# A change to a kernel

A Trainium2 kernel in Tile for eight cores. Each change is traced through the code before it is run; then its result is given, and at the end why.

## The inputs

From the reference program:

~~~python
kernel_name = 'mk_prb_d2_jaxref_r8_631ba5'
~~~

The reference program's inputs, by name, type and shape, before any split over the cores:

~~~text
L0_attn_x: bfloat16 [2, 1024, 128]
L0_attn_Wq: bfloat16 [128, 128]
L0_attn_bq: bfloat16 [128]
L0_attn_Wk: bfloat16 [128, 128]
L0_attn_bk: bfloat16 [128]
L0_attn_Wv: bfloat16 [128, 128]
L0_attn_bv: bfloat16 [128]
L0_attn_Wo: bfloat16 [128, 128]
L0_attn_bo: bfloat16 [128]
L0_ffn_Wr: bfloat16 [8, 128]
L0_ffn_W1: bfloat16 [8, 128, 512]
L0_ffn_b1: bfloat16 [8, 512]
L0_ffn_W2: bfloat16 [8, 512, 128]
L0_ffn_b2: bfloat16 [8, 128]
L1_attn_Wq: bfloat16 [1024, 128]
L1_attn_Wk: bfloat16 [256, 128]
L1_attn_Wv: bfloat16 [256, 128]
L1_attn_Wo: bfloat16 [128, 1024]
L1_ffn_W_in: bfloat16 [2040, 128]
L1_ffn_b_in: bfloat16 [2040]
L1_ffn_W_out: bfloat16 [128, 2040]
~~~

## The kernel

This version passes the check below. Parts that the changes do not touch are left out, as marked.

~~~python
import math
from contextlib import ExitStack
import numpy as np
from concourse import bass, mybir
F32 = mybir.dt.float32
BF = mybir.dt.bfloat16
I16 = mybir.dt.int16
U16 = mybir.dt.uint16
U8 = mybir.dt.uint8
A = mybir.AluOpType
AF = mybir.ActivationFunctionType
AX = mybir.AxisListType
ds = bass.ds
GRP = [list(range(8))]
HS = ("core_b", "hbm")
NCOUNT = 5
ASET = "natural_log_exp_and_others"
WAVES = [(7, 0), (6, 1), (5, 2), (4, 3)]
POS = {0: 0, 1: 1, 6: 2, 7: 3, 2: 0, 3: 1, 4: 2, 5: 3}
ORDER = [
    ("A", 0), ("M",), ("C", 0, 0), ("F1",), ("A", 1), ("F2", 0), ("C", 0, 1), ("C", 1, 0), ("F2", 1),
    ("C", 0, 2), ("C", 1, 1), ("A", 2), ("F0",), ("C", 0, 3), ("C", 1, 2), ("C", 0, 4), ("C", 1, 3), ("A", 3), ("X", 0),
    ("C", 1, 4), ("C", 2, 0), ("P", 0, (0, 1, 2, 3)), ("X", 1), ("F3", 0), ("F3", 1), ("C", 3, 0), ("P", 1, (0, 2)),
    ("C", 2, 1), ("EA",), ("C", 3, 1), ("C", 2, 2), ("C", 3, 2), ("C", 2, 3), ("C", 3, 3), ("C", 2, 4),
    ("C", 3, 4), ("X", 2), ("P", 2, (0, 2)), ("X", 3), ("P", 3, (0, 2)), ("EB",),
]
CT = 60.0
BITS = 128.0 / math.log(2.0)
SHIFT = 20.0
def input_shard_spec():
    return {
        "L0_attn_x": ("core_a", None, None),
        "L0_attn_Wq": (HS, None),
        "L0_attn_Wk": (HS, None),
        "L0_attn_Wv": (HS, None),
# ... lines 36 to 42 left out
    }
def _norm_ppf(p):
    lo, hi = -8.0, 8.0
    for _ in range(80):
        m = 0.5 * (lo + hi)
        if 0.5 * (1.0 + math.erf(m / math.sqrt(2.0))) < p:
            lo = m
        else:
            hi = m
    return 0.5 * (lo + hi)
def _tables():
    S, DH = 1024, 64
# ... lines 55 to 59 left out
    zt = np.zeros((128, 4, 4, 8), np.float32)
# ... lines 61 to 74 left out
def kernel(tc, ins, outs):
    nc = tc.nc
    V, S, G, T, SY = nc.vector, nc.scalar, nc.gpsimd, nc.tensor, nc.sync
# ... lines 78 to 83 left out
    with ExitStack() as st:
        cp = st.enter_context(tc.tile_pool(name="cp", bufs=1))
        ps0 = ExitStack()
        lp = ps0.enter_context(tc.tile_pool(name="lp", bufs=1))
        wk0 = ps0.enter_context(tc.tile_pool(name="wk0", bufs=2))
        ps = ps0.enter_context(tc.tile_pool(name="ps", bufs=1, space=bass.MemoryType.PSUM))
        def big(name="big"):
            return ps.tile([128, 1024], F32, name=name, tag="big", bufs=2)
        def cntp(name="cnt"):
            return ps.tile([128, 512], F32, name=name, tag="cnt", bufs=2)
        def tpp(name="tp"):
            return ps.tile([128, 8, 128], BF, name=name, tag="tp", bufs=1)
        def pvp(name="pv"):
            return ps.tile([128, 512], F32, name=name, tag="pv", bufs=1)
        man = st.enter_context(tc.manual_schedule(engines={mybir.EngineType.Activation}))
        S.preload_act_table_set(ASET)
        pid = nc.partition_id()
        bb = pid // 4
        jj = pid % 4
        x = ins["L0_attn_x"]
        xb = lp.tile([128, 10, 128], BF, name="xb")
        SY.dma_start(out=xb[:, 0:8, :], in_=x[0].rearrange("(n p) d -> p n d", p=128))
        SY.dma_start(out=xb[:, 8:10, :], in_=x[0, ds(jj * 256, 256), :].rearrange("(n p) d -> p n d", p=128))
        wqkv = lp.tile([96, 128], BF, name="wqkv")
        S.dma_start(out=wqkv[0:32], in_=ins["L0_attn_Wq"][:, :])
        S.dma_start(out=wqkv[32:64], in_=ins["L0_attn_Wk"][:, :])
        S.dma_start(out=wqkv[64:96], in_=ins["L0_attn_Wv"][:, :])
        brow = lp.tile([1, 3, 128], BF, name="brow")
        V.memset(brow[:], 0.0)
        for n, nm in enumerate(("bq", "bk")):
# ... lines 114 to 117 left out
        S.dma_start(out=brow[:, 2, 0:32], in_=ins["L0_attn_bv"][:].rearrange("(o e) -> o e", o=1))
        ident = cp.tile([128, 128], BF, name="ident")
        G.dma_start(out=ident[:], in_=id_d[:, :])
        tri = cp.tile([128, 128], BF, name="tri")
        G.dma_start(out=tri[:], in_=tri_d[:, :])
        wr = lp.tile([8, 128], BF, name="wr")
        SY.dma_start(out=wr[:], in_=ins["L0_ffn_Wr"][:, :])
        b2 = lp.tile([9, 128], BF, name="b2")
        SY.dma_start(out=b2[0:8], in_=ins["L0_ffn_b2"][:, :])
        SY.dma_start(out=b2[8:9], in_=ins["L0_attn_bo"][:].rearrange("(o d) -> o d", o=1))
        b1 = lp.tile([8, 512], BF, name="b1")
        SY.dma_start(out=b1[:], in_=ins["L0_ffn_b1"][:, :])
        w1 = lp.tile([128, 8, 512], BF, name="w1")
        w2 = lp.tile([128, 8, 4, 128], BF, name="w2")
# ... lines 132 to 137 left out
        wo0 = lp.tile([128, 128], BF, name="wo0")
        SY.dma_start(out=wo0[:], in_=ins["L0_attn_Wo"][:, :])
        wq1 = lp.tile([128, 2, 128], BF, name="wq1")
        SY.dma_start(out=wq1[:], in_=ins["L1_attn_Wq"][:, :].rearrange("(c p) d -> p c d", p=128))
        wkv1 = lp.tile([128, 128], BF, name="wkv1")
        SY.dma_start(out=wkv1[0:64], in_=ins["L1_attn_Wk"][:, :])
        SY.dma_start(out=wkv1[64:128], in_=ins["L1_attn_Wv"][:, :])
        wo1 = lp.tile([128, 256], BF, name="wo1")
        SY.dma_start(out=wo1[:], in_=ins["L1_attn_Wo"][:, :])
        cs = cp.tile([128, 2, 1024], BF, name="cs")
        G.dma_start(out=cs[:], in_=cs_d[:, :, :])
        zt = cp.tile([128, 4, 4, 8], F32, name="zt")
        SY.dma_start(out=zt[:], in_=zt_d[:, :, :, :])
        win = lp.tile([128, 16, 128], BF, name="win")
        SY.dma_start(out=win[:, 0:15, :], in_=ins["L1_ffn_W_in"][0:1920, :].rearrange("(n p) d -> p n d", p=128))
        SY.dma_start(out=win[0:120, 15, :], in_=ins["L1_ffn_W_in"][1920:2040, :])
        bin_ = cp.tile([1, 2040], BF, name="bin")
        SY.dma_start(out=bin_[:], in_=ins["L1_ffn_b_in"][:].rearrange("(o d) -> o d", o=1))
        wout = cp.tile([128, 2040], BF, name="wout")
        SY.dma_start(out=wout[:], in_=ins["L1_ffn_W_out"][:, :])
        gm = cp.tile([128, 8, 2, 129], BF, name="gm")
        G.memset(gm[:], 0.0)
        for i in range(8):
            G.tensor_copy(gm[0:64, i, 0, 65:129], ident[0:64, 0:64])
            G.tensor_copy(gm[64:128, i, 1, 65:129], ident[64:128, 64:128])
        kTm = lp.tile([128, 4, 1024], BF, name="kTm")
        G.memset(kTm[:], 0.0)
        ones = cp.tile([1, 512], BF, name="ones")
        V.memset(ones[:], 1.0)
        epsb = cp.tile([128, 1], F32, name="epsb")
        V.memset(epsb[:], 1e-5)
        shb = cp.tile([128, 1], F32, name="shb")
        V.memset(shb[:], -SHIFT)
        def ln_stats(srcs, n, tag):
            mv = (cp if tag == "1" else lp).tile([128, n, 2], F32, name="mv" + tag)
            for k, s in enumerate(srcs):
                bs = wk0.tile([128, 6], F32, name="bs" + tag, tag="bs", bufs=4)
                V.bn_stats(bs[:], s)
                V.bn_aggr(mv[:, k, :], bs[:])
            rstd = (cp if tag == "1" else lp).tile([128, n], F32, name="rstd" + tag)
            S.activation(rstd[:], mv[:, :, 1], AF.Ln, bias=epsb[:])
            S.activation(rstd[:], rstd[:], AF.Exp, scale=-0.5)
            return mv, rstd
        mv0, rs0 = ln_stats([xb[:, k, :] for k in range(8)], 8, "0")
        mvo0 = lp.tile([128, 2, 2], F32, name="mvo0")
        rso0 = lp.tile([128, 2], F32, name="rso0")
        V.tensor_copy(mvo0[:], mv0[:, ds(jj * 2, 2), :])
        V.tensor_copy(rso0[:], rs0[:, ds(jj * 2, 2)])
        xn = lp.tile([128, 8, 128], BF, name="xn")
        for k in range(8):
            V.tensor_scalar(xn[:, k, :], xb[:, k, :], mv0[:, k, 0:1], rs0[:, k : k + 1], A.subtract, A.mult)
        xnT = lp.tile([128, 1024], BF, name="xnT")
        tp = tpp()
        for k in range(8):
            T.transpose(tp[:, k, :], xn[:, k, :], ident[:])
        V.tensor_copy(xnT[:], tp[:].rearrange("p a b -> p (a b)"))
        def hilo(dst_f, dst_hl, src, mv, rs, k0):
            for k in range(2):
                V.tensor_scalar(dst_f[:, k, :], src(k), mv(k), rs(k), A.subtract, A.mult)
            V.tensor_copy(dst_hl[:, 0], dst_f[:])
            V.tensor_tensor(dst_hl[:, 1], dst_f[:], dst_hl[:, 0], A.subtract)
        xof = lp.tile([128, 2, 128], F32, name="xof")
        xohl = lp.tile([128, 2, 2, 128], BF, name="xohl")
        hilo(xof, xohl, lambda k: xb[:, 8 + k, :], lambda k: mvo0[:, k, 0:1], lambda k: rso0[:, k : k + 1], 0)
        xoT = lp.tile([128, 2, 256], BF, name="xoT")
        tp = tpp()
        for v in range(2):
            for k in range(2):
                T.transpose(tp[:, 2 * v + k, :], xohl[:, v, k, :], ident[:])
        V.tensor_copy(xoT[:].rearrange("p v t -> p (v t)"), tp[:, 0:4, :].rearrange("p a b -> p (a b)"))
        wpad = lp.tile([128, 2, 128], BF, name="wpad")
        V.memset(wpad[:], 0.0)
        wvT = lp.tile([128, 32], BF, name="wvT")
        tp = tpp()
        T.transpose(tp[:, 0, 0:96], wqkv[:], ident[0:96, 0:96])
        for n in range(2):
# ... lines 214 to 218 left out
        qkT = lp.tile([128, 2, 1024], BF, name="qkT")
        bcol = lp.tile([128, 2], F32, name="bcol")
        bvb = lp.tile([128, 32], F32, name="bvb")
        pb = cntp("pb")
        for n in range(2):
            T.matmul(pb[:, n : n + 1], brow[:, n, :], ones[:, 0:1], start=True, stop=True)
        T.matmul(pb[:, 64:96], ones[:, 0:128], brow[:, 2, 0:32], start=True, stop=True)
        V.tensor_copy(bcol[:], pb[:, 0:2])
        V.tensor_copy(bvb[:], pb[:, 64:96])
        for n in range(2):
            pq = big()
            for c in range(2):
                o = pq[:, 512 * c : 512 * c + 512]
                T.matmul(o, wpad[:, n, :], xnT[:, 512 * c : 512 * c + 512], start=True, stop=True)
            for c in range(2):
                cl = slice(512 * c, 512 * c + 512)
                if n == 0:
                    V.tensor_scalar(qkT[:, n, cl], pq[:, cl], bcol[:, 0:1], None, A.add)
# ... lines 237 to 241 left out
        vaug = lp.tile([128, 8, 4, 9], BF, name="vaug")
# ... lines 243 to 247 left out
        V.tensor_tensor(
            vaug[:, :, :, 0:8],
            pvv[:, 0:256].rearrange("p (n h e) -> p n h e", h=4, e=8),
            bvb[:].rearrange("p (h e) -> p h e", e=8).unsqueeze(1).broadcast_to([128, 8, 4, 8]),
            A.add,
        )
        mine = lp.tile([128, 512], BF, name="mine")
        wrT = lp.tile([128, 8], BF, name="wrT")
        tp = tpp()
        T.transpose(tp[:, 0, 0:8], wr[:], ident[0:8, 0:8])
        V.tensor_copy(wrT[:], tp[:, 0, 0:8])
        lg = cntp()
        for k in range(2):
            for v in range(2):
                T.matmul(lg[:, 8 * k : 8 * k + 8], xoT[:, v, 128 * k : 128 * k + 128], wrT[:], start=(v == 0), stop=(v == 1))
        comb = lp.tile([128, 2, 8], F32, name="comb")
        combb = lp.tile([128, 2, 8], BF, name="combb")
        for k in range(2):
            m8 = wk0.tile([128, 8], F32, name="m8", tag="m8")
            V.max(m8[:], lg[:, 8 * k : 8 * k + 8])
            nm = wk0.tile([128, 1], F32, name="nm", tag="nm")
            V.tensor_scalar(nm[:], m8[:, 0:1], -1.0, None, A.mult)
            ex = wk0.tile([128, 8], F32, name="ex", tag="ex")
            sm = wk0.tile([128, 1], F32, name="sm", tag="sm")
            S.activation(ex[:], lg[:, 8 * k : 8 * k + 8], AF.Exp, bias=nm[:], accum_out=sm[:])
            V.reciprocal(sm[:], sm[:])
            mk = wk0.tile([128, 8], F32, name="mk", tag="mk")
            V.tensor_scalar(mk[:], lg[:, 8 * k : 8 * k + 8], m8[:, 1:2], sm[:], A.is_ge, A.mult)
            V.tensor_tensor(comb[:, k, :], mk[:], ex[:], A.mult)
            V.tensor_copy(combb[:, k, :], comb[:, k, :])
        tp = tpp()
        cT = lp.tile([9, 256], BF, name="cT")
        V.memset(cT[:], 1.0)
        for k in range(2):
            T.transpose(tp[0:8, k, :], combb[:, k, :], ident[:])
        V.tensor_copy(cT[0:8, :], tp[0:8, 0:2, :].rearrange("p a b -> p (a b)"))
        b1T = lp.tile([128, 4, 8], F32, name="b1T")
        tp = tpp()
        for m in range(4):
            T.transpose(tp[:, m, 0:8], b1[:, 128 * m : 128 * m + 128], ident[0:8, 0:8])
        V.tensor_copy(b1T[:], tp[:, 0:4, 0:8])
        att = lp.tile([128, 4, 8, 8], BF, name="att")
        for h in range(4):
            hp = slice(32 * h, 32 * h + 8)
            pts = []
            for j in range(8):
                n = 1024 - 128 * j
                sp = big("sT")
                for c in range(0, n, 512):
                    w = min(512, n - c)
                    T.matmul(
                        sp[:, c : c + w],
                        kTm[:, h, 128 * j : 128 * j + 128],
                        qkT[:, 0, 128 * j + c : 128 * j + c + w],
                        start=True,
                        stop=True,
                    )
                pt = wk0.tile([128, n], BF, name="pt%d" % j, tag="pt%d" % j)
                S.activation(pt[:], sp[:, 0:n], AF.Exp, scale=1.0 / math.sqrt(8.0))
                G.tensor_tensor(pt[:, 0:128], pt[:, 0:128], tri[:], A.mult)
                pts.append(pt)
            pv = pvp()
            for i in range(8):
                for j in range(i + 1):
                    T.matmul(
                        pv[:, 9 * i : 9 * i + 9],
                        pts[j][:, 128 * (i - j) : 128 * (i - j) + 128],
                        vaug[:, j, h, :],
                        start=(j == 0),
# ... lines 317 to 319 left out
            rec = wk0.tile([128, 8, 1], F32, name="rec0", tag="rec0")
            V.reciprocal(rec[:], pvr[:, :, 8:9])
            V.tensor_tensor(
                mine[:, 0:256].rearrange("p (i h e) -> p i h e", h=4, e=8)[:, :, h, :],
                pvr[:, :, 0:8],
                rec[:].broadcast_to([128, 8, 8]),
                A.mult,
            )
        wo0T = cp.tile([128, 128], BF, name="wo0T")
        wq1T = cp.tile([128, 256], BF, name="wq1T")
        wq1R = cp.tile([128, 256], BF, name="wq1R")
        wk1T = cp.tile([128, 128], BF, name="wk1T")
        wk1R = cp.tile([128, 128], BF, name="wk1R")
        wv1T = cp.tile([128, 64], BF, name="wv1T")
        wo1T = cp.tile([128, 2, 128], BF, name="wo1T")
        tp = tpp()
# ... lines 336 to 355 left out
        yacc = lp.tile([128, 2, 128], F32, name="yacc")
        py = cntp()
# ... lines 358 to 360 left out
        for e in range(8):
# ... lines 362 to 365 left out
            hT = wk0.tile([128, 4, 256], BF, name="hT", tag="hT")
# ... lines 367 to 384 left out
        every = lp.tile([128, 8, 512], BF, name="every")
# ... lines 386 to 389 left out
        winT = cp.tile([128, 16, 128], BF, name="winT")
        woutT = cp.tile([128, 16, 128], BF, name="woutT")
# ... lines 392 to 402 left out
        att4 = lp.tile([128, 8, 4, 32], BF, name="att4")
        moe4 = lp.tile([128, 4, 2, 128], BF, name="moe4")
# ... lines 405 to 409 left out
        attT = lp.tile([128, 8, 128], BF, name="attT")
        tp = tpp()
# ... lines 412 to 421 left out
        for k in range(8):
            T.matmul(x1p[:, 128 * k : 128 * k + 128], attT[:, k, :], wo0T[:], start=False, stop=True, skip_group_check=True)
        x1 = x1p[:].rearrange("p (k d) -> p k d", d=128)
        mv1, rs1 = ln_stats([x1[:, k, :] for k in range(8)], 8, "1")
        xn1 = lp.tile([128, 8, 128], BF, name="xn1")
        for k in range(8):
            V.tensor_scalar(xn1[:, k, :], x1[:, k, :], mv1[:, k, 0:1], rs1[:, k : k + 1], A.subtract, A.mult)
        x1o = cp.tile([128, 2, 128], F32, name="x1o")
        V.tensor_copy(x1o[:], x1[:, ds(jj * 2, 2), :])
        mvo1 = cp.tile([128, 2, 2], F32, name="mvo1")
        rso1 = cp.tile([128, 2], F32, name="rso1")
        V.tensor_copy(mvo1[:], mv1[:, ds(jj * 2, 2), :])
        V.tensor_copy(rso1[:], rs1[:, ds(jj * 2, 2)])
        xn1T = cp.tile([128, 1024], BF, name="xn1T")
        tp = tpp()
# ... lines 437 to 440 left out
        l1 = st.enter_context(tc.tile_pool(name="l1", bufs=1))
        wk = st.enter_context(tc.tile_pool(name="wk", bufs=2))
        ps = st.enter_context(tc.tile_pool(name="ps1", bufs=1, space=bass.MemoryType.PSUM))
        def sps(name="s1"):
            return ps.tile([128, 512], F32, name=name, tag="s1", bufs=2)
        def cntp(name="cnt"):
            return ps.tile([128, 512], F32, name=name, tag="cnt1", bufs=2)
        def tpp(name="tp"):
            return ps.tile([128, 8, 128], BF, name=name, tag="tp1", bufs=2)
        def pvp(name="pv"):
            return ps.tile([128, 512], F32, name=name, tag="pv1", bufs=2)
        qT = l1.tile([128, 2, 1024], BF, name="qT")
        kT = l1.tile([128, 1024], BF, name="kT")
# ... lines 454 to 457 left out
        ):
            for c in range(2):
                cl = slice(512 * c, 512 * c + 512)
                parts = []
                for n, w in enumerate((wa, wb)):
                    p = sps("proj")
                    T.matmul(p[:], w, xn1T[:, cl], start=True, stop=True)
                    pe = wk.tile([128, 512], BF, name="ropee", tag="ropee", bufs=2)
                    S.copy(pe[:], p[:])
                    r = wk.tile([128, 512], BF, name="ropep", tag="ropep", bufs=4)
# ... lines 468 to 470 left out
        v1 = l1.tile([128, 8, 65], BF, name="v1")
# ... lines 472 to 476 left out
        TT_ = l1.tile([128, 4, 2, 8], F32, name="TT_")
        TL_ = l1.tile([128, 4, 2, 8], F32, name="TL_")
        TH_ = l1.tile([128, 4, 2, 8], F32, name="TH_")
        def moments():
            ktok = l1.tile([128, 8, 129], BF, name="ktok")
# ... lines 482 to 486 left out
            for i0, i1 in ((4, 8), (0, 4)):
                pg = pvp("pg")
                for i in range(i0, i1):
                    o = pg[:, 65 * (i - i0) : 65 * (i - i0) + 65]
                    for j in range(i + 1):
                        T.matmul(o, ktok[:, j, 0:128], ktok[:, j, 64:129], start=(j == 0), stop=(j == i))
                for t in range(2):
                    hp = slice(64 * t, 64 * t + 64)
                    V.tensor_copy(gm[hp, i0:i1, t, 0:65], pg[hp, 0 : 65 * (i1 - i0)].rearrange("p (i e) -> p i e", e=65))
            m2 = l1.tile([128, 4, 8], F32, name="m2")
            mu = l1.tile([128, 4, 8], F32, name="mu")
            pm = pvp("pm")
            pmr = pm[:, 0:32].rearrange("p (w t) -> p w t", w=4)
            for w in range(4):
                for g, i in enumerate(WAVES[w]):
                    pz = cntp("pz")
                    for u in range(2):
                        ql = qT[:, u, 128 * i : 128 * i + 128]
                        T.matmul(pz[:, 256 * u : 256 * u + 256].rearrange("p (t e) -> p t e", t=2)[:, :, 0:64], ql, gm[:, i, :, 0:64], start=True, stop=True, skip_group_check=True)
                        T.matmul(pz[:, 256 * u : 256 * u + 256].rearrange("p (t e) -> p t e", t=2)[:, :, 64:128], ql, gm[:, i, :, 65:129], start=True, stop=True, skip_group_check=True)
                        T.matmul(pmr[:, w, 4 * g + 2 * u : 4 * g + 2 * u + 2], ql, gm[:, i, :, 64], start=True, stop=True, skip_group_check=True)
                    pzr = pz[:].rearrange("p (h t e) -> p h t e", t=2, e=64)
                    zq = wk.tile([128, 4, 64], F32, name="zq", tag="zq")
                    S.copy(zq[:], pzr[:, :, 1, :])
                    zz = wk.tile([128, 4, 64], F32, name="zz", tag="zz")
                    V.tensor_tensor(zz[:], pzr[:, :, 0, :], zq[:], A.mult)
                    V.tensor_reduce(m2[:, w, 4 * g : 4 * g + 4], zz[:], AX.X, A.add)
            V.tensor_tensor(mu[:], pmr, zt[:, :, 2, :], A.mult)
            V.tensor_tensor(m2[:], m2[:], zt[:, :, 2, :], A.mult)
            mm = l1.tile([128, 4, 8], F32, name="mm")
            V.tensor_tensor(mm[:], mu[:], mu[:], A.mult)
            V.tensor_tensor(m2[:], m2[:], mm[:], A.subtract)
            V.tensor_scalar(m2[:], m2[:], 1e-12, None, A.max)
            S.activation(m2[:], m2[:], AF.Ln)
            S.activation(m2[:], m2[:], AF.Exp, scale=0.5)
            V.tensor_scalar(mu[:], mu[:], BITS, 16256.0 - 5.5 - SHIFT * BITS, A.mult, A.add)
            V.tensor_tensor(mm[:], m2[:], zt[:, :, 0, :], A.mult)
            V.tensor_tensor(TT_[:, :, 0, :], mm[:], mu[:], A.add)
# ... lines 525 to 529 left out
        iot = l1.tile([128, 9], F32, name="iot")
        for r in range(9):
            G.memset(iot[:, r : r + 1], float(r))
        negm = l1.tile([128, 128], BF, name="negm")
        G.tensor_scalar(negm[:], tri[:], -1.0, 3.0e30, A.add, A.mult)
        sA = l1.tile([128, 6, 128], BF, name="sA")
        sB = l1.tile([128, 4, 128], BF, name="sB")
        W = []
        for w in range(4):
            d = {}
            d["TL"], d["TH"], d["TT"] = TL_[:, w], TH_[:, w], TT_[:, w]
            d["cand"] = l1.tile([128, 8, 9], F32, name="cand%d" % w)
            G.memset(d["cand"][:, :, 0:1], 65536.0)
            d["thr"] = l1.tile([128, 8], F32, name="thr%d" % w)
            d["e"] = [
                l1.tile([128, 4, 128 * (i + 1)], BF, name="e%d" % i)
# ... lines 546 to 548 left out
        def stage_a(w):
            d = W[w]
            for g, i in enumerate(WAVES[w]):
                N = 128 * (i + 1)
# ... lines 553 to 558 left out
                        sp = sps("s1")
# ... lines 560 to 570 left out
        def stage_c(w, it):
# ... lines 572 to 575 left out
            if act_b:
                i = WAVES[w][1]
                sgn = wk.tile([128, 4], F32, name="sgn", tag="sgn")
                bias = tt[:, 0, 4:8]
                if it == NCOUNT - 1:
                    bt = wk.tile([128, 4], F32, name="bt", tag="bt")
                    V.tensor_scalar(bt[:], tt[:, 0, 4:8], 0.5, None, A.add)
                    bias = bt[:]
                for h in range(4):
                    sg = wk.tile([128, 512], BF, name="sg", tag="sg")
                    S.activation(
# ... lines 587 to 590 left out
                        scale=-1.0,
                        accum_out=sgn[:, h : h + 1],
                    )
            pc = cntp("pc")
            for t in range(nd):
                g, h = t // 4, t % 4
                N = 128 * (WAVES[w][g] + 1)
                mk = wk.tile([128, N], BF, name="mk1", tag="mk1", bufs=4)
                V.tensor_scalar(mk[:], d["e"][g][:, h, :].bitcast(I16), tt[:, 0, t : t + 1], None, A.is_gt)
                for c in range(0, N, 64):
                    T.matmul(pc[:, 64 * t : 64 * t + 64], ident[:], mk[:, c : c + 64], start=(c == 0), stop=(c + 64 == N))
            V.tensor_reduce(tt[:, 1, 0:nd], pc[:, 0 : 64 * nd].rearrange("p (h c) -> p h c", c=64), AX.X, A.add)
            if act_b:
                V.tensor_scalar(tt[:, 1, 4:8], sgn[:], -0.5, 64.0 * (WAVES[w][1] + 1), A.mult, A.add)
            if it < NCOUNT - 1:
                up = wk.tile([128, 2, 8], U8, name="up", tag="up")
                V.tensor_scalar(up[:], tt[:, 1:2, :].broadcast_to([128, 2, 8]), 64.5, None, A.is_gt)
                dn = wk.tile([128, 2, 8], U8, name="dn", tag="dn")
# ... lines 609 to 611 left out
                dd = wk.tile([128, 2, 8], F32, name="dd", tag="dd")
                V.tensor_tensor(dd[:], th, tl, A.subtract)
                rr = wk.tile([128, 8], F32, name="rr", tag="rr")
                V.reciprocal(rr[:], dd[:, 1, :])
                V.tensor_tensor(rr[:], rr[:], dd[:, 0, :], A.mult)
                ww = wk.tile([128, 8], F32, name="ww", tag="ww")
# ... lines 618 to 622 left out
        def stage_x(w):
            d = W[w]
            tt, cand = d["TT"], d["cand"]
            for t in range(8):
                g, h = t // 4, t % 4
                N = 128 * (WAVES[w][g] + 1)
                y = wk.tile([128, N], I16, name="y", tag="y")
                V.tensor_scalar(y[:], d["e"][g][:, h, :].bitcast(I16), tt[:, 0, t : t + 1], 1.0, A.subtract, A.subtract)
                V.max(cand[:, t, 1:9], y[:].bitcast(U16))
            rk = wk.tile([128, 8, 1], F32, name="rk", tag="rk")
            V.tensor_scalar(rk[:, :, 0], tt[:, 1, :], -1.0, 64.0, A.mult, A.add)
            oh = wk.tile([128, 8, 9], F32, name="oh", tag="oh")
# ... lines 635 to 638 left out
            pk = wk.tile([128, 8], F32, name="pk", tag="pk")
            V.tensor_reduce(pk[:], oh[:], AX.X, A.add)
            V.scalar_tensor_tensor(d["thr"][:], pk[:], 65535.0, tt[:, 0, :], A.subtract, A.add)
        def stage_p(w, pool_heads):
            d = W[w]
            for g, i in enumerate(WAVES[w]):
                N = 128 * (i + 1)
                e = d["e"][g]
                po = pvp("po")
                for h in range(4):
                    mk = wk.tile([128, N], BF, name="mk2", tag="mk2", bufs=4)
                    V.tensor_scalar(mk[:], e[:, h, :].bitcast(I16), d["thr"][:, 4 * g + h : 4 * g + h + 1], None, A.is_ge)
                    p = wk.tile([128, N], BF, name="p1", tag="p1", bufs=4)
# ... lines 652 to 655 left out
                    pT = wk.tile([128, 8, 128], BF, name="pT", tag="pT")
# ... lines 657 to 660 left out
                rec = wk.tile([128, 4, 1], F32, name="rec1", tag="rec1")
                V.reciprocal(rec[:], por[:, :, 64:65])
                o1 = wk.tile([128, 4, 64], BF, name="o1", tag="o1")
# ... lines 664 to 667 left out
                oT = wk.tile([128, 2, 128], BF, name="oT", tag="oT")
# ... lines 669 to 674 left out
        xn1o = l1.tile([128, 2, 128], F32, name="xn1o")
        x1hl = l1.tile([128, 2, 2, 128], BF, name="x1hl")
        x1oT = l1.tile([128, 2, 256], BF, name="x1oT")
        def ffn_0():
            for c in range(2):
                tp = tpp()
                for k in range(8):
                    n = c * 8 + k
                    w = 120 if n == 15 else 128
                    T.transpose(tp[0:w, k, :], wout[:, 128 * n : 128 * n + w], ident[:])
                if c == 0:
                    V.tensor_copy(woutT[:, 0:8, :], tp[:])
                else:
                    V.tensor_copy(woutT[:, 8:15, :], tp[:, 0:7, :])
                    V.tensor_copy(woutT[0:120, 15, :], tp[0:120, 7, :])
        acts = [l1.tile([128, 8, 255], BF, name="act%d" % k) for k in range(2)]
        def ffn_1():
            hilo(xn1o, x1hl, lambda k: x1o[:, k, :], lambda k: mvo1[:, k, 0:1], lambda k: rso1[:, k : k + 1], 0)
            tp = tpp()
            for v in range(2):
                for k in range(2):
                    T.transpose(tp[:, 2 * v + k, :], x1hl[:, v, k, :], ident[:])
            V.tensor_copy(x1oT[:].rearrange("p v t -> p (v t)"), tp[:, 0:4, :].rearrange("p a b -> p (a b)"))
            for k in range(2):
                af = acts[k][:].rearrange("p t n -> p (t n)")
                for c in range(4):
                    pf = sps("ff")
                    n0 = 510 * c
                    for v in range(2):
                        T.matmul(pf[:, 0:510], x1oT[:, v, 128 * k : 128 * k + 128], winTf[:, n0 : n0 + 510], start=(v == 0), stop=False)
                    T.matmul(pf[:, 0:510], ones[:, 0:128], bin_[:, n0 : n0 + 510], start=False, stop=True)
                    S.activation(af[:, n0 : n0 + 510], pf[:, 0:510], AF.Silu)
            S.preload_act_table_set(ASET)
        def ffn_2(k):
            act = acts[k]
            dec = wk.tile([128, 8, 255], BF, name="dec", tag="dec", bufs=1)
            V.tensor_scalar(dec[:], act[:], 0.0, None, A.is_gt)
            mt = wk.tile([128, 8, 255], BF, name="mt", tag="mt", bufs=1)
            G.memset(mt[:, :, 0:1], 1.0)
            for d in range(7):
                p0, p1 = 2**d - 1, 2 ** (d + 1) - 1
                w = 2**d
                nxt = mt[:, :, p1 : p1 + 2 * w].rearrange("p t (n c) -> p t n c", c=2)
                G.tensor_tensor(nxt[:, :, :, 1], mt[:, :, p0 : p0 + w], dec[:, :, p0 : p0 + w], A.mult)
                G.tensor_tensor(nxt[:, :, :, 0], mt[:, :, p0 : p0 + w], nxt[:, :, :, 1], A.subtract)
            G.tensor_tensor(act[:], act[:], mt[:], A.mult)
        def ffn_3(k):
            actf = acts[k][:].rearrange("p t n -> p (t n)")
            aT = wk.tile([128, 16, 128], BF, name="aT", tag="aT", bufs=1)
            for c in range(2):
                tp = tpp()
                for u in range(8):
                    n = c * 8 + u
                    w = 120 if n == 15 else 128
                    T.transpose(tp[0:w, u, :], actf[:, 128 * n : 128 * n + w], ident[:])
                if c == 0:
                    S.copy(aT[:, 0:8, :], tp[:])
                else:
                    S.copy(aT[:, 8:15, :], tp[:, 0:7, :])
                    S.copy(aT[0:120, 15, :], tp[0:120, 7, :])
            pw = pvp("pw2")
            for n in range(16):
                w = 120 if n == 15 else 128
                T.matmul(pw[:, 0:128], aT[0:w, n, :], woutT[0:w, n, :], start=(n == 0), stop=(n == 15))
            V.tensor_tensor(sA[:, 4 + k, :], pw[:, 0:128], x1o[:, k, :], A.add)
        gA = l1.tile([128, 8, 768], BF, name="gA")
        gB = l1.tile([128, 8, 512], BF, name="gB")
        def exch(dst, src):
            with tc.collective(replica_groups=GRP, shared_outs=[dst[:]], sems=1) as cc:
                (recv,) = cc.sems
                inc = cc.remote_dma_broadcast_einops(
                    dst[:], src[:].rearrange("p k d -> p (k d)"), remote_sem=recv, repeat="R p f -> S p R f"
                )
                cc.wait_inc(recv, inc, acquire=[dst[:]])
        out = outs[0]
        def finish(src, blocks):
            for b in range(2):
# ... lines 752 to 763 left out
                fin = wk.tile([128, 4, 128], BF, name="fin", tag="fin", bufs=4)
                V.tensor_copy(fin[:].rearrange("p k d -> p (k d)"), pr[:])
                n = 0
                while n < 4:
                    m = n + 1
                    while m < 4 and blocks[m] == blocks[m - 1] + 1:
                        m += 1
                    i0 = blocks[n]
                    SY.dma_start(
                        out=out[b, 128 * i0 : 128 * (i0 + m - n), :].rearrange("(k p) d -> p k d", p=128),
                        in_=fin[:, n:m, :],
                    )
                    n = m
        for step in ORDER:
# ... lines 778 to 786 left out
            elif fn == "P":
                stage_p(*args)
            elif fn == "F0":
                ffn_0()
            elif fn == "F1":
                ffn_1()
            elif fn == "F2":
                ffn_2(*args)
            elif fn == "F3":
                ffn_3(*args)
            elif fn == "EA":
                exch(gA, sA)
            elif fn == "EB":
                exch(gB, sB)
                finish(gA, [0, 1, 6, 7])
                finish(gB, [2, 3, 4, 5])
~~~

## The check

Each version is built for the chip and then run in the instruction-level simulator with its race detector on. The run must end, and the outputs must be finite and agree with the reference within bounds. A version can fail by a data race, a semaphore race, a deadlock, NaN or inf, wrong values, a read of memory that it has not written, or a refusal by the build. The simulator fills memory that was never written with NaN and refuses most reads of bytes that still belong to an earlier tile. Tile gives a tile its slot at its first write; tiles of one tag take their slots in the order in which the code first writes them, while other ready work may be reordered; a deadlock over slots is found when the kernel is built.

## Change 1, to the kernel above

~~~diff
--- before.py
+++ after.py
@@ -17,13 +17,17 @@
 ASET = "natural_log_exp_and_others"
 WAVES = [(7, 0), (6, 1), (5, 2), (4, 3)]
 POS = {0: 0, 1: 1, 6: 2, 7: 3, 2: 0, 3: 1, 4: 2, 5: 3}
-ORDER = [
-    ("A", 0), ("M",), ("C", 0, 0), ("F1",), ("A", 1), ("F2", 0), ("C", 0, 1), ("C", 1, 0), ("F2", 1),
-    ("C", 0, 2), ("C", 1, 1), ("A", 2), ("F0",), ("C", 0, 3), ("C", 1, 2), ("C", 0, 4), ("C", 1, 3), ("A", 3), ("X", 0),
-    ("C", 1, 4), ("C", 2, 0), ("P", 0, (0, 1, 2, 3)), ("X", 1), ("F3", 0), ("F3", 1), ("C", 3, 0), ("P", 1, (0, 2)),
-    ("C", 2, 1), ("EA",), ("C", 3, 1), ("C", 2, 2), ("C", 3, 2), ("C", 2, 3), ("C", 3, 3), ("C", 2, 4),
-    ("C", 3, 4), ("X", 2), ("P", 2, (0, 2)), ("X", 3), ("P", 3, (0, 2)), ("EB",),
-]
+ORDER = (
+    [("A", 0), ("M",), ("C", 0, 0), ("F1",), ("A", 1), ("F2", 0), ("C", 0, 1), ("F2", 1), ("A", 2), ("A", 3)]
+    + [("C", 0, n) for n in range(2, 5)]
+    + [("X", 0), ("P", 0, (0, 1, 2, 3)), ("F0",)]
+    + [("C", 1, n) for n in range(5)]
+    + [("X", 1), ("P", 1, (0, 1, 2, 3)), ("F3", 0), ("F3", 1)]
+    + [("C", 2, n) for n in range(5)]
+    + [("EA",), ("X", 2), ("P", 2, (0, 2))]
+    + [("C", 3, n) for n in range(5)]
+    + [("X", 3), ("P", 3, (0, 2)), ("EB",)]
+)
 CT = 60.0
 BITS = 128.0 / math.log(2.0)
 SHIFT = 20.0
@@ -95,7 +99,8 @@
             return ps.tile([128, 8, 128], BF, name=name, tag="tp", bufs=1)
         def pvp(name="pv"):
             return ps.tile([128, 512], F32, name=name, tag="pv", bufs=1)
-        man = st.enter_context(tc.manual_schedule(engines={mybir.EngineType.Activation}))
+        man = ExitStack()
+        man.enter_context(tc.manual_schedule(engines={mybir.EngineType.Activation}))
         S.preload_act_table_set(ASET)
         pid = nc.partition_id()
         bb = pid // 4
@@ -155,13 +160,14 @@
         SY.dma_start(out=bin_[:], in_=ins["L1_ffn_b_in"][:].rearrange("(o d) -> o d", o=1))
         wout = cp.tile([128, 2040], BF, name="wout")
         SY.dma_start(out=wout[:], in_=ins["L1_ffn_W_out"][:, :])
-        gm = cp.tile([128, 8, 2, 129], BF, name="gm")
-        G.memset(gm[:], 0.0)
-        for i in range(8):
-            G.tensor_copy(gm[0:64, i, 0, 65:129], ident[0:64, 0:64])
-            G.tensor_copy(gm[64:128, i, 1, 65:129], ident[64:128, 64:128])
+        gm = cp.tile([128, 8, 2, 65], BF, name="gm")
+        sel2 = cp.tile([128, 2], BF, name="sel2")
         kTm = lp.tile([128, 4, 1024], BF, name="kTm")
         G.memset(kTm[:], 0.0)
+        G.memset(gm[:], 0.0)
+        G.memset(sel2[:], 0.0)
+        G.memset(sel2[0:64, 0:1], 1.0)
+        G.memset(sel2[64:128, 1:2], 1.0)
         ones = cp.tile([1, 512], BF, name="ones")
         V.memset(ones[:], 1.0)
         epsb = cp.tile([128, 1], F32, name="epsb")
@@ -178,33 +184,6 @@
             S.activation(rstd[:], mv[:, :, 1], AF.Ln, bias=epsb[:])
             S.activation(rstd[:], rstd[:], AF.Exp, scale=-0.5)
             return mv, rstd
-        mv0, rs0 = ln_stats([xb[:, k, :] for k in range(8)], 8, "0")
-        mvo0 = lp.tile([128, 2, 2], F32, name="mvo0")
-        rso0 = lp.tile([128, 2], F32, name="rso0")
-        V.tensor_copy(mvo0[:], mv0[:, ds(jj * 2, 2), :])
-        V.tensor_copy(rso0[:], rs0[:, ds(jj * 2, 2)])
-        xn = lp.tile([128, 8, 128], BF, name="xn")
-        for k in range(8):
-            V.tensor_scalar(xn[:, k, :], xb[:, k, :], mv0[:, k, 0:1], rs0[:, k : k + 1], A.subtract, A.mult)
-        xnT = lp.tile([128, 1024], BF, name="xnT")
-        tp = tpp()
-        for k in range(8):
-            T.transpose(tp[:, k, :], xn[:, k, :], ident[:])
-        V.tensor_copy(xnT[:], tp[:].rearrange("p a b -> p (a b)"))
-        def hilo(dst_f, dst_hl, src, mv, rs, k0):
-            for k in range(2):
-                V.tensor_scalar(dst_f[:, k, :], src(k), mv(k), rs(k), A.subtract, A.mult)
-            V.tensor_copy(dst_hl[:, 0], dst_f[:])
-            V.tensor_tensor(dst_hl[:, 1], dst_f[:], dst_hl[:, 0], A.subtract)
-        xof = lp.tile([128, 2, 128], F32, name="xof")
-        xohl = lp.tile([128, 2, 2, 128], BF, name="xohl")
-        hilo(xof, xohl, lambda k: xb[:, 8 + k, :], lambda k: mvo0[:, k, 0:1], lambda k: rso0[:, k : k + 1], 0)
-        xoT = lp.tile([128, 2, 256], BF, name="xoT")
-        tp = tpp()
-        for v in range(2):
-            for k in range(2):
-                T.transpose(tp[:, 2 * v + k, :], xohl[:, v, k, :], ident[:])
-        V.tensor_copy(xoT[:].rearrange("p v t -> p (v t)"), tp[:, 0:4, :].rearrange("p a b -> p (a b)"))
         wpad = lp.tile([128, 2, 128], BF, name="wpad")
         V.memset(wpad[:], 0.0)
         wvT = lp.tile([128, 32], BF, name="wvT")
@@ -216,7 +195,6 @@
                 tp[:, 0, 32 * n : 32 * n + 32].rearrange("p (h e) -> p h e", e=8),
             )
         V.tensor_copy(wvT[:], tp[:, 0, 64:96])
-        qkT = lp.tile([128, 2, 1024], BF, name="qkT")
         bcol = lp.tile([128, 2], F32, name="bcol")
         bvb = lp.tile([128, 32], F32, name="bvb")
         pb = cntp("pb")
@@ -225,6 +203,30 @@
         T.matmul(pb[:, 64:96], ones[:, 0:128], brow[:, 2, 0:32], start=True, stop=True)
         V.tensor_copy(bcol[:], pb[:, 0:2])
         V.tensor_copy(bvb[:], pb[:, 64:96])
+        mv0, rs0 = ln_stats([xb[:, k, :] for k in range(8)], 8, "0")
+        mvo0 = lp.tile([128, 2, 2], F32, name="mvo0")
+        rso0 = lp.tile([128, 2], F32, name="rso0")
+        V.tensor_copy(mvo0[:], mv0[:, ds(jj * 2, 2), :])
+        V.tensor_copy(rso0[:], rs0[:, ds(jj * 2, 2)])
+        xn = lp.tile([128, 8, 128], BF, name="xn")
+        nb0 = lp.tile([128, 8], F32, name="nb0")
+        V.scalar_tensor_tensor(nb0[:], mv0[:, :, 0], -1.0, rs0[:], A.mult, A.mult)
+        for k in range(8):
+            if k % 2:
+                S.activation(xn[:, k, :], xb[:, k, :], AF.Identity, bias=nb0[:, k : k + 1], scale=rs0[:, k : k + 1])
+            else:
+                V.tensor_scalar(xn[:, k, :], xb[:, k, :], mv0[:, k, 0:1], rs0[:, k : k + 1], A.subtract, A.mult)
+        xnT = lp.tile([128, 1024], BF, name="xnT")
+        tp = tpp()
+        for k in range(8):
+            T.transpose(tp[:, k, :], xn[:, k, :], ident[:])
+        V.tensor_copy(xnT[:], tp[:].rearrange("p a b -> p (a b)"))
+        def hilo(dst_f, dst_hl, src, mv, rs, k0):
+            for k in range(2):
+                V.tensor_scalar(dst_f[:, k, :], src(k), mv(k), rs(k), A.subtract, A.mult)
+            V.tensor_copy(dst_hl[:, 0], dst_f[:])
+            V.tensor_tensor(dst_hl[:, 1], dst_f[:], dst_hl[:, 0], A.subtract)
+        qkT = lp.tile([128, 2, 1024], BF, name="qkT")
         for n in range(2):
             pq = big()
             for c in range(2):
@@ -252,60 +254,8 @@
             A.add,
         )
         mine = lp.tile([128, 512], BF, name="mine")
-        wrT = lp.tile([128, 8], BF, name="wrT")
-        tp = tpp()
-        T.transpose(tp[:, 0, 0:8], wr[:], ident[0:8, 0:8])
-        V.tensor_copy(wrT[:], tp[:, 0, 0:8])
-        lg = cntp()
-        for k in range(2):
-            for v in range(2):
-                T.matmul(lg[:, 8 * k : 8 * k + 8], xoT[:, v, 128 * k : 128 * k + 128], wrT[:], start=(v == 0), stop=(v == 1))
-        comb = lp.tile([128, 2, 8], F32, name="comb")
-        combb = lp.tile([128, 2, 8], BF, name="combb")
-        for k in range(2):
-            m8 = wk0.tile([128, 8], F32, name="m8", tag="m8")
-            V.max(m8[:], lg[:, 8 * k : 8 * k + 8])
-            nm = wk0.tile([128, 1], F32, name="nm", tag="nm")
-            V.tensor_scalar(nm[:], m8[:, 0:1], -1.0, None, A.mult)
-            ex = wk0.tile([128, 8], F32, name="ex", tag="ex")
-            sm = wk0.tile([128, 1], F32, name="sm", tag="sm")
-            S.activation(ex[:], lg[:, 8 * k : 8 * k + 8], AF.Exp, bias=nm[:], accum_out=sm[:])
-            V.reciprocal(sm[:], sm[:])
-            mk = wk0.tile([128, 8], F32, name="mk", tag="mk")
-            V.tensor_scalar(mk[:], lg[:, 8 * k : 8 * k + 8], m8[:, 1:2], sm[:], A.is_ge, A.mult)
-            V.tensor_tensor(comb[:, k, :], mk[:], ex[:], A.mult)
-            V.tensor_copy(combb[:, k, :], comb[:, k, :])
-        tp = tpp()
-        cT = lp.tile([9, 256], BF, name="cT")
-        V.memset(cT[:], 1.0)
-        for k in range(2):
-            T.transpose(tp[0:8, k, :], combb[:, k, :], ident[:])
-        V.tensor_copy(cT[0:8, :], tp[0:8, 0:2, :].rearrange("p a b -> p (a b)"))
-        b1T = lp.tile([128, 4, 8], F32, name="b1T")
-        tp = tpp()
-        for m in range(4):
-            T.transpose(tp[:, m, 0:8], b1[:, 128 * m : 128 * m + 128], ident[0:8, 0:8])
-        V.tensor_copy(b1T[:], tp[:, 0:4, 0:8])
         att = lp.tile([128, 4, 8, 8], BF, name="att")
-        for h in range(4):
-            hp = slice(32 * h, 32 * h + 8)
-            pts = []
-            for j in range(8):
-                n = 1024 - 128 * j
-                sp = big("sT")
-                for c in range(0, n, 512):
-                    w = min(512, n - c)
-                    T.matmul(
-                        sp[:, c : c + w],
-                        kTm[:, h, 128 * j : 128 * j + 128],
-                        qkT[:, 0, 128 * j + c : 128 * j + c + w],
-                        start=True,
-                        stop=True,
-                    )
-                pt = wk0.tile([128, n], BF, name="pt%d" % j, tag="pt%d" % j)
-                S.activation(pt[:], sp[:, 0:n], AF.Exp, scale=1.0 / math.sqrt(8.0))
-                G.tensor_tensor(pt[:, 0:128], pt[:, 0:128], tri[:], A.mult)
-                pts.append(pt)
+        def pv0(h, pts):
             pv = pvp()
             for i in range(8):
                 for j in range(i + 1):
@@ -325,6 +275,75 @@
                 rec[:].broadcast_to([128, 8, 8]),
                 A.mult,
             )
+        xof = lp.tile([128, 2, 128], F32, name="xof")
+        xohl = lp.tile([128, 2, 2, 128], BF, name="xohl")
+        xoT = lp.tile([128, 2, 256], BF, name="xoT")
+        wrT = lp.tile([128, 8], BF, name="wrT")
+        comb = lp.tile([128, 2, 8], F32, name="comb")
+        combb = lp.tile([128, 2, 8], BF, name="combb")
+        cT = lp.tile([9, 256], BF, name="cT")
+        b1T = lp.tile([128, 4, 8], F32, name="b1T")
+        def own_tokens():
+            hilo(xof, xohl, lambda k: xb[:, 8 + k, :], lambda k: mvo0[:, k, 0:1], lambda k: rso0[:, k : k + 1], 0)
+            tp = tpp()
+            for v in range(2):
+                for k in range(2):
+                    T.transpose(tp[:, 2 * v + k, :], xohl[:, v, k, :], ident[:])
+            V.tensor_copy(xoT[:].rearrange("p v t -> p (v t)"), tp[:, 0:4, :].rearrange("p a b -> p (a b)"))
+            tp = tpp()
+            T.transpose(tp[:, 0, 0:8], wr[:], ident[0:8, 0:8])
+            V.tensor_copy(wrT[:], tp[:, 0, 0:8])
+            lg = cntp()
+            for k in range(2):
+                for v in range(2):
+                    T.matmul(lg[:, 8 * k : 8 * k + 8], xoT[:, v, 128 * k : 128 * k + 128], wrT[:], start=(v == 0), stop=(v == 1))
+            for k in range(2):
+                m8 = wk0.tile([128, 8], F32, name="m8", tag="m8")
+                V.max(m8[:], lg[:, 8 * k : 8 * k + 8])
+                nm = wk0.tile([128, 1], F32, name="nm", tag="nm")
+                V.tensor_scalar(nm[:], m8[:, 0:1], -1.0, None, A.mult)
+                ex = wk0.tile([128, 8], F32, name="ex", tag="ex")
+                sm = wk0.tile([128, 1], F32, name="sm", tag="sm")
+                S.activation(ex[:], lg[:, 8 * k : 8 * k + 8], AF.Exp, bias=nm[:], accum_out=sm[:])
+                V.reciprocal(sm[:], sm[:])
+                mk = wk0.tile([128, 8], F32, name="mk", tag="mk")
+                V.tensor_scalar(mk[:], lg[:, 8 * k : 8 * k + 8], m8[:, 1:2], sm[:], A.is_ge, A.mult)
+                V.tensor_tensor(comb[:, k, :], mk[:], ex[:], A.mult)
+                V.tensor_copy(combb[:, k, :], comb[:, k, :])
+            tp = tpp()
+            V.memset(cT[:], 1.0)
+            for k in range(2):
+                T.transpose(tp[0:8, k, :], combb[:, k, :], ident[:])
+            V.tensor_copy(cT[0:8, :], tp[0:8, 0:2, :].rearrange("p a b -> p (a b)"))
+            tp = tpp()
+            for m in range(4):
+                T.transpose(tp[:, m, 0:8], b1[:, 128 * m : 128 * m + 128], ident[0:8, 0:8])
+            V.tensor_copy(b1T[:], tp[:, 0:4, 0:8])
+        prev = None
+        for h in range(4):
+            pts = []
+            for j in range(8):
+                if j == 3 and prev is not None:
+                    pv0(h - 1, prev)
+                n = 1024 - 128 * j
+                sp = big("sT")
+                for c in range(0, n, 512):
+                    w = min(512, n - c)
+                    T.matmul(
+                        sp[:, c : c + w],
+                        kTm[:, h, 128 * j : 128 * j + 128],
+                        qkT[:, 0, 128 * j + c : 128 * j + c + w],
+                        start=True,
+                        stop=True,
+                    )
+                pt = wk0.tile([128, n], BF, name="pt%d" % j, tag="pt%d" % j)
+                S.activation(pt[:], sp[:, 0:n], AF.Exp, scale=1.0 / math.sqrt(8.0))
+                G.tensor_tensor(pt[:, 0:128], pt[:, 0:128], tri[:], A.mult)
+                pts.append(pt)
+            prev = pts
+            if h == 0:
+                own_tokens()
+        pv0(3, prev)
         wo0T = cp.tile([128, 128], BF, name="wo0T")
         wq1T = cp.tile([128, 256], BF, name="wq1T")
         wq1R = cp.tile([128, 256], BF, name="wq1R")
@@ -424,8 +443,13 @@
         x1 = x1p[:].rearrange("p (k d) -> p k d", d=128)
         mv1, rs1 = ln_stats([x1[:, k, :] for k in range(8)], 8, "1")
         xn1 = lp.tile([128, 8, 128], BF, name="xn1")
+        nb1 = lp.tile([128, 8], F32, name="nb1")
+        V.scalar_tensor_tensor(nb1[:], mv1[:, :, 0], -1.0, rs1[:], A.mult, A.mult)
         for k in range(8):
-            V.tensor_scalar(xn1[:, k, :], x1[:, k, :], mv1[:, k, 0:1], rs1[:, k : k + 1], A.subtract, A.mult)
+            if k % 2:
+                S.activation(xn1[:, k, :], x1[:, k, :], AF.Identity, bias=nb1[:, k : k + 1], scale=rs1[:, k : k + 1])
+            else:
+                V.tensor_scalar(xn1[:, k, :], x1[:, k, :], mv1[:, k, 0:1], rs1[:, k : k + 1], A.subtract, A.mult)
         x1o = cp.tile([128, 2, 128], F32, name="x1o")
         V.tensor_copy(x1o[:], x1[:, ds(jj * 2, 2), :])
         mvo1 = cp.tile([128, 2, 2], F32, name="mvo1")
@@ -442,9 +466,9 @@
         wk = st.enter_context(tc.tile_pool(name="wk", bufs=2))
         ps = st.enter_context(tc.tile_pool(name="ps1", bufs=1, space=bass.MemoryType.PSUM))
         def sps(name="s1"):
-            return ps.tile([128, 512], F32, name=name, tag="s1", bufs=2)
+            return ps.tile([128, 512], F32, name=name, tag="s1", bufs=4)
         def cntp(name="cnt"):
-            return ps.tile([128, 512], F32, name=name, tag="cnt1", bufs=2)
+            return ps.tile([128, 512], F32, name=name, tag="s1", bufs=4)
         def tpp(name="tp"):
             return ps.tile([128, 8, 128], BF, name=name, tag="tp1", bufs=2)
         def pvp(name="pv"):
@@ -492,28 +516,37 @@
                         T.matmul(o, ktok[:, j, 0:128], ktok[:, j, 64:129], start=(j == 0), stop=(j == i))
                 for t in range(2):
                     hp = slice(64 * t, 64 * t + 64)
-                    V.tensor_copy(gm[hp, i0:i1, t, 0:65], pg[hp, 0 : 65 * (i1 - i0)].rearrange("p (i e) -> p i e", e=65))
+                    V.tensor_copy(gm[hp, i0:i1, t, :], pg[hp, 0 : 65 * (i1 - i0)].rearrange("p (i e) -> p i e", e=65))
             m2 = l1.tile([128, 4, 8], F32, name="m2")
             mu = l1.tile([128, 4, 8], F32, name="mu")
+            mm = l1.tile([128, 4, 8], F32, name="mm")
             pm = pvp("pm")
-            pmr = pm[:, 0:32].rearrange("p (w t) -> p w t", w=4)
+            pmu = pm[:, 0:32].rearrange("p (w t) -> p w t", w=4)
+            pm2 = pm[:, 32:64].rearrange("p (w t) -> p w t", w=4)
             for w in range(4):
+                yt = cntp("yt")
                 for g, i in enumerate(WAVES[w]):
-                    pz = cntp("pz")
+                    T.matmul(
+                        yt[:, 256 * g : 256 * g + 256], gm[:, i, :, 0:64], qT[:, :, 128 * i : 128 * i + 128], start=True, stop=True
+                    )
+                zz = wk.tile([128, 2, 2, 128], BF, name="zz", tag="zz")
+                for g, i in enumerate(WAVES[w]):
+                    V.tensor_tensor(
+                        zz[:, g],
+                        yt[:, 256 * g : 256 * g + 256].rearrange("p (u q) -> p u q", u=2),
+                        qT[:, :, 128 * i : 128 * i + 128],
+                        A.mult,
+                    )
+                for g, i in enumerate(WAVES[w]):
                     for u in range(2):
-                        ql = qT[:, u, 128 * i : 128 * i + 128]
-                        T.matmul(pz[:, 256 * u : 256 * u + 256].rearrange("p (t e) -> p t e", t=2)[:, :, 0:64], ql, gm[:, i, :, 0:64], start=True, stop=True, skip_group_check=True)
-                        T.matmul(pz[:, 256 * u : 256 * u + 256].rearrange("p (t e) -> p t e", t=2)[:, :, 64:128], ql, gm[:, i, :, 65:129], start=True, stop=True, skip_group_check=True)
-                        T.matmul(pmr[:, w, 4 * g + 2 * u : 4 * g + 2 * u + 2], ql, gm[:, i, :, 64], start=True, stop=True, skip_group_check=True)
-                    pzr = pz[:].rearrange("p (h t e) -> p h t e", t=2, e=64)
-                    zq = wk.tile([128, 4, 64], F32, name="zq", tag="zq")
-                    S.copy(zq[:], pzr[:, :, 1, :])
-                    zz = wk.tile([128, 4, 64], F32, name="zz", tag="zz")
-                    V.tensor_tensor(zz[:], pzr[:, :, 0, :], zq[:], A.mult)
-                    V.tensor_reduce(m2[:, w, 4 * g : 4 * g + 4], zz[:], AX.X, A.add)
-            V.tensor_tensor(mu[:], pmr, zt[:, :, 2, :], A.mult)
-            V.tensor_tensor(m2[:], m2[:], zt[:, :, 2, :], A.mult)
-            mm = l1.tile([128, 4, 8], F32, name="mm")
+                        t0 = 4 * g + 2 * u
+                        T.matmul(
+                            pmu[:, w, t0 : t0 + 2], qT[:, u, 128 * i : 128 * i + 128], gm[:, i, :, 64],
+                            start=True, stop=True, skip_group_check=True,
+                        )
+                        T.matmul(pm2[:, w, t0 : t0 + 2], zz[:, g, u, :], sel2[:], start=True, stop=True, skip_group_check=True)
+            V.tensor_tensor(mu[:], pmu, zt[:, :, 2, :], A.mult)
+            V.tensor_tensor(m2[:], pm2, zt[:, :, 2, :], A.mult)
             V.tensor_tensor(mm[:], mu[:], mu[:], A.mult)
             V.tensor_tensor(m2[:], m2[:], mm[:], A.subtract)
             V.tensor_scalar(m2[:], m2[:], 1e-12, None, A.max)
@@ -595,7 +628,7 @@
             for t in range(nd):
                 g, h = t // 4, t % 4
                 N = 128 * (WAVES[w][g] + 1)
-                mk = wk.tile([128, N], BF, name="mk1", tag="mk1", bufs=4)
+                mk = wk.tile([128, N], BF, name="mk1", tag="mk1", bufs=6)
                 V.tensor_scalar(mk[:], d["e"][g][:, h, :].bitcast(I16), tt[:, 0, t : t + 1], None, A.is_gt)
                 for c in range(0, N, 64):
                     T.matmul(pc[:, 64 * t : 64 * t + 64], ident[:], mk[:, c : c + 64], start=(c == 0), stop=(c + 64 == N))
@@ -704,7 +737,7 @@
                         T.matmul(pf[:, 0:510], x1oT[:, v, 128 * k : 128 * k + 128], winTf[:, n0 : n0 + 510], start=(v == 0), stop=False)
                     T.matmul(pf[:, 0:510], ones[:, 0:128], bin_[:, n0 : n0 + 510], start=False, stop=True)
                     S.activation(af[:, n0 : n0 + 510], pf[:, 0:510], AF.Silu)
-            S.preload_act_table_set(ASET)
+            return S.preload_act_table_set(ASET)
         def ffn_2(k):
             act = acts[k]
             dec = wk.tile([128, 8, 255], BF, name="dec", tag="dec", bufs=1)
@@ -774,6 +807,7 @@
                         in_=fin[:, n:m, :],
                     )
                     n = m
+        queue = ExitStack()
         for step in ORDER:
             fn, args = step[0], step[1:]
             if fn == "M":
@@ -789,12 +823,15 @@
             elif fn == "F0":
                 ffn_0()
             elif fn == "F1":
-                ffn_1()
+                after = ffn_1()
+                man.close()
+                queue.enter_context(tc.issue_after(after.ins))
             elif fn == "F2":
                 ffn_2(*args)
             elif fn == "F3":
                 ffn_3(*args)
             elif fn == "EA":
+                queue.close()
                 exch(gA, sA)
             elif fn == "EB":
                 exch(gB, sB)
~~~

### Trace

1. Hunks in order.
   - `ORDER` is rewritten.
   - `man` gets its own ExitStack.
   - `gm` goes from 129 to 65 columns, and `sel2` [128,2] is new.
   - The layer-0 norm moves below `pb`; odd `k` go to `S.activation(..., AF.Identity)`, using new `nb0`.
   - The own-token and router code becomes `own_tokens`, called at `h == 0`.
   - The PV part becomes `pv0`, delayed by one head (tags `pt0`..`pt7`, `pv`, `rec0`).
   - `nb1` and the split norm appear for `xn1`.
   - `cntp` joins tag `s1`, bufs 4.
   - `moments` is reworked (`yt`, `zz`, `pm`).
   - `mk1` goes to 6 bufs.
   - `ffn_1` returns the table preload.
   - `man.close()` and `issue_after` follow F1; `queue.close()` comes at EA.

2. PSUM. The first pool is unchanged: `big` 2×2, `cnt` 2, `tp` 1, `pv` 1, which is 8 banks. In `ps1`, `s1` has 4 tiles of 512×4 = 2048 bytes, `tp1` 2 tiles of 8·128·2 = 2048 bytes, `pv1` 2: again 8 banks of 8.

3. SBUF. `gm` falls from 8·2·129·2 = 4128 to 2080 bytes. `zq` (4·64·4·2 = 2048 over two slots) goes. `zz` is 2·2·128·2 = 1024 bytes per slot, as before. `mk1` gains 2×2048 = 4096. The net is about zero plus `sel2`, `nb0` and `nb1`. The absolute total cannot be formed, and growth is negligible.

4. Do delayed heads exhaust `pt%d` with bufs=2? Head 0 takes slot 0, head 1 slot 1. Head 2, j=0 wants head 0's `pt0` slot; its reader `pv0(0, prev)` was traced at head 1, j=3, so it precedes. Head 3, j=0 wants head 1's, read by `pv0(1)` at head 2, j=3. The last, `pv0(3, prev)`, follows the loop. Every release depends only on earlier code. `pts` is rebound per head while `prev` keeps the old list, so the tiles read are head h-1's, and `mine[..., h, :]` takes the parameter h.

5. Does `own_tokens` block ACT? Its `Exp` on `lg` stands after all eight head-0 exps. Its inputs are `xoT` (from `hilo`, `mvo0`, `rso0`, written earlier) and `wrT`. `tp` has one slot, and its uses are copied out in order: `xoT`, `wrT`, `cT`, `b1T`. `hilo` is defined before the call. `comb`, `cT` and `b1T` are allocated outside the function, so the later expert loop sees the same names. `V.memset(cT[:], 1.0)` still precedes the copy to rows 0:8, leaving row 8 at one. No wait points forward.

6. Did `hp` matter in the head loop? Printed `pv0` lines do not use it; lines 317 to 319 are unseen, between `start=(j == 0),` and `rec`. Nothing can be concluded from them.

7. Split norm: is the affine right? `nb0 = (mean * -1) * rstd`; Identity gives `rstd*x - mean*rstd`, equal to the subtract-and-multiply form. The Trainium skill's ScalarE page allows scale and bias as [128,1] operands. For `xn1`, odd `k` read PSUM `x1` from ACT while DVE reads even `k` in the same bank (k=0..3 share one). Simultaneous reads in one bank and quadrant would collide; the accesses go through a tile, whose same-bank accesses by two engines are serialised. The bank question is answered by that dependency tracking.

8. `moments` layout. `gm` is zeroed by `G.memset(gm[:], 0.0)`. The copy then writes half t, blocks i0:i1, index t, all 65 columns, from `pg[hp, 0:260]` seen as 4×65. The cross halves stay zero. `gm[:, i, :, 0:64]` as stationary gives 128 output rows (t,e) with contraction over 128 partitions; the moving operand `qT[:, :, 128*i:...]` has 2·128 = 256 columns; output `yt[:, 256g:256g+256]` is 256 columns. For w=0: i=7 fills 0:256, i=0 fills 256:512; w=3: i=4, 3. Element counts agree; the stationary's two free dimensions step 65 and 1, an access pattern along the partition. Whether the builder insists on equal rank of output and moving operand is not settled by a printed line.

9. `zz`: one PSUM input `yt` and one SBUF input `qT`, legal on VectorE. Both are viewed as [128,2,128], and both slots of g are written before the reads. `sel2` has ones in rows 0:64 of column 0 and 64:128 of column 1, so the product yields q'Gq for t=0 and t=1 in columns `t0`, `t0+1` with `t0 = 4g+2u`. That ordering matches the old (u,t) reshape; `pmu` uses the same `t0`. Columns reach 63.

10. Could `start=True` inside one `pm` bank harm neighbours? The flag clears bits, not data, as the Trainium skill's PSUM page states, and every group here is one matmul. Nothing accumulates after a clear. The same holds for the two halves of `yt`.

11. bf16 rounding of `zz`: each of 64 terms has relative error up to about 2^-8, and their sum averages it. The result sets the initial thresholds in `TT_`, which the count rounds then correct before `stage_x` takes exact maxima. A shift of order 0.1 % in the variance estimate moves the starting point slightly. How the brackets update is partly left out.

12. `s1` now serves `proj`, `pvv`, `yt`, `s1`, `pc`, `ff` and `pr`. Can an earlier tile wait for a later one? `pc` depends on `mk` and `e`, both earlier; `ff` on `x1oT`; `yt` on `gm` and `qT`. Each tile is consumed by code before later demands, with four slots. For `stage_c` the `sg` activations precede `pc` and use SBUF. No cycle shows.

13. `ORDER` dependencies: A2 and A3 precede C2 and C3; each wave runs C 0..4, then X, then P. F1, F2 0, F2 1, F0 precede F3 0 and F3 1. EA follows P0, P1 and both F3, which fill `sA` 0..5. EB follows P2 and P3, which fill `sB`. `("P", 1, (0, 1, 2, 3))` moves more products to GpSimd, on SBUF operands as P0 already does. Body lines of `stage_p` are partly left out.

14. After `man.close()`, can an Exp slip among the Silus? The ones traced up to EA carry an edge behind the returned preload. After EA, ACT work in C3 needs `e` from A3, which sits behind that edge; P2 and P3 likewise. Edges run from earlier to later code, so no loop. `man` closes while younger pools stay open; the stack for manual scheduling is separate from theirs. That the preload call returns an object with `.ins` is builder behaviour not printed.

15. Weighing: no certain fault was found. The riskiest new access is the two-dimensional stationary `gm[:, i, :, 0:64]` with its 256-column output; the count 2·64 = 128 rows by 2·128 columns closes its shape, and the memset closes its zero halves. Residual risk lies in builder acceptance and in unseen bracket code. The forecast is a pass.

Verdict before the run: it passes the check (chance of passing: 77 in 100).

### Result

The version was refused by the build.

~~~text
AssertionError: matmul: the stationary operand (lhsT) lowers to [[1040, 128], [65, 2], [1, 64]], which must be a [K, M] pattern with exactly one free dimension (got 3 dims including the partition dim); slice or rearrange lhsT so its free dims merge (the compiler back end: "RHS AP can only have one free dimension")
~~~

## Trying a fix

The message describes a stationary operand of 128 partitions with a row of 1040 elements, which is `gm`: 8·2·65. Its free dims `[65, 2]` and `[1, 64]` come from `gm[:, i, :, 0:64]`, which change 1 moved from the moving operand to lhsT. The step between the halves is 65 but the inner run is 64, because each half keeps its sum column, so the dims cannot merge. Step 8 saw these steps but not the rule. A repair can put both 64-column halves side by side and keep the sum columns reachable. Storing 128 Gram columns and then 2 sum columns does so with one matmul per block; two stationary loads would double them. The copy from `pg` and the `pmu` operand must follow. The `yt` output takes the moving operand's shape, as in the earlier calls.

~~~diff
--- before.py
+++ after.py
@@ -161,5 +161,5 @@
         wout = cp.tile([128, 2040], BF, name="wout")
         SY.dma_start(out=wout[:], in_=ins["L1_ffn_W_out"][:, :])
-        gm = cp.tile([128, 8, 2, 65], BF, name="gm")
+        gm = cp.tile([128, 8, 130], BF, name="gm")
         sel2 = cp.tile([128, 2], BF, name="sel2")
         kTm = lp.tile([128, 4, 1024], BF, name="kTm")
@@ -517,5 +517,7 @@
                 for t in range(2):
                     hp = slice(64 * t, 64 * t + 64)
-                    V.tensor_copy(gm[hp, i0:i1, t, :], pg[hp, 0 : 65 * (i1 - i0)].rearrange("p (i e) -> p i e", e=65))
+                    pgr = pg[hp, 0 : 65 * (i1 - i0)].rearrange("p (i e) -> p i e", e=65)
+                    V.tensor_copy(gm[hp, i0:i1, 64 * t : 64 * t + 64], pgr[:, :, 0:64])
+                    V.tensor_copy(gm[hp, i0:i1, 128 + t], pgr[:, :, 64])
             m2 = l1.tile([128, 4, 8], F32, name="m2")
             mu = l1.tile([128, 4, 8], F32, name="mu")
@@ -528,5 +530,9 @@
                 for g, i in enumerate(WAVES[w]):
                     T.matmul(
-                        yt[:, 256 * g : 256 * g + 256], gm[:, i, :, 0:64], qT[:, :, 128 * i : 128 * i + 128], start=True, stop=True
+                        yt[:, 256 * g : 256 * g + 256].rearrange("p (u q) -> p u q", u=2),
+                        gm[:, i, 0:128],
+                        qT[:, :, 128 * i : 128 * i + 128],
+                        start=True,
+                        stop=True,
                     )
                 zz = wk.tile([128, 2, 2, 128], BF, name="zz", tag="zz")
@@ -542,5 +548,5 @@
                         t0 = 4 * g + 2 * u
                         T.matmul(
-                            pmu[:, w, t0 : t0 + 2], qT[:, u, 128 * i : 128 * i + 128], gm[:, i, :, 64],
+                            pmu[:, w, t0 : t0 + 2], qT[:, u, 128 * i : 128 * i + 128], gm[:, i, 128:130],
                             start=True, stop=True, skip_group_check=True,
                         )
~~~

The stationary operand becomes one contiguous free dim of 128, and `gm` stays at 2080 bytes per partition. Row order (t, e) is unchanged, the memset still zeroes the cross halves, and two copies per half fill all that the old copy filled. The other printed stationary operands have one free dim. The remaining risk is a fault hidden until now: a left-out use of `gm`, the `.ins` of the preload, or the new scheduling edges. A pass is more likely than not. Chance of passing: 78 in 100.

The patched version passed the check.

The pass confirms the new `gm` layout as a whole: the build accepts it and the outputs agree; it was not run on a chip. The patch cures the fault for the check and keeps one matmul per block. It adds four copies: `moments` now makes eight VectorE copies into `gm` where it made four. The need of the `rearrange` on the `yt` output is not proven.

## Why change 1 failed

The deciding rule comes from the message: a stationary operand must be a [K, M] pattern with exactly one free dimension. Two free dimensions, each with a count above one, merge only when the outer step equals the inner step times the inner count; here that would be 64, and the step is 65. Before the change the same kind of slice, `gm[:, i, :, 0:64]`, was the moving operand, while `ql`, a plain run of 128 columns of `qT`, was the stationary one. That role kept the gap in `gm` harmless.

On a chip. The build refuses this version, so no program exists and nothing reaches a chip.

The trace in hindsight. Step 8 went wrong. It saw that "the stationary's two free dimensions step 65 and 1" and then accepted them as "an access pattern along the partition", testing only that the sizes agree. It raised builder acceptance solely as equal rank of output and moving operand, and left that open. Step 15 then named this very operand as the riskiest and closed it by element count.

The printed code gave a hint. The stationary operands in the other printed `T.matmul` calls, such as `ident[:]`, `ktok[:, j, 0:128]` and `wpad[:, n, :]`, each reduce to one run.

Step 3's row sizes for `gm`, 4128 and 2080 bytes, recount correctly, and the patched version keeps 2080.

To carry over. When a change gives a matmul a new or reshaped stationary operand, for instance by moving a tensor over from the moving side, write out its step and count pairs and check that the free dimensions merge into one; a correct element count is not enough.
